# A change to a kernel

A Trainium2 kernel in raw Bass. Each change is traced through the code before it is run; then its result is given, and at the end why.

## The inputs

The reference program's inputs, by name, type and shape:

~~~text
L0_attn_x: float32 [16, 256, 128]
L0_attn_W_qkv: float32 [128, 384]
L0_attn_b_qkv: float32 [384]
L0_attn_W_out: float32 [128, 128]
L0_attn_b_out: float32 [128]
L0_ffn_ln1_g: float32 [128]
L0_ffn_ln1_b: float32 [128]
L0_ffn_attn_w: float32 [128, 128]
L0_ffn_ln2_g: float32 [128]
L0_ffn_ln2_b: float32 [128]
L0_ffn_gate_w: float32 [8, 128]
L0_ffn_gate_proj: float32 [8, 512, 128]
L0_ffn_up_proj: float32 [8, 512, 128]
L0_ffn_down_proj: float32 [8, 128, 512]
~~~

## The kernel

This version passes the check below. Parts that the changes do not touch are left out, as marked.

~~~python
import concourse.bass as bass
import concourse.mybir as mybir
from contextlib import ExitStack
import numpy as np
F32 = mybir.dt.float32
F32R = mybir.dt.float32r
BF16 = mybir.dt.bfloat16
I32 = mybir.dt.int32
U32 = mybir.dt.uint32
ALU = mybir.AluOpType
ACT = mybir.ActivationFunctionType
AX = mybir.AxisListType
B, S, D = 16, 256, 128
P = 128
NT = S // P
T = B * S
E, TOPK, INTER = 8, 2, 512
NC = INTER // P
EPS = 1e-5
QSCALE = float(D) ** -0.5
C_SHIFT, C_R, C_W, C_DST = D, D + 1, D + 2, D + 3
ROW = D + 4
REGION = T + P
PAD_ROW = E * REGION
X_ROWS = PAD_ROW + P
Y_ROWS = T * TOPK
MOE_TILES = T * TOPK // P + E - 1
TOKEN_TILES = T // P
RES = D // 2
A_COLS = D + 2 * E
GROUPS = B // 2
GT = 2 * NT
CHUNKS = 8
SLOTS = 8
LAST = GROUPS - 1
LAST_FROM = SLOTS * (LAST - 1)
LAST_SLOTS = MOE_TILES - LAST_FROM
FILL = 5
STEADY = CHUNKS * FILL
TILE_FROM = STEADY
def plan_of(i):
    return min(i // SLOTS + 1, LAST)
X_LOADS = [(0, 2), (2, 4), (4, 8), (8, 12), (12, 16)]
X_LOAD_OF = {b: i for i, (lo, hi) in enumerate(X_LOADS) for b in range(lo, hi)}
WQ, WK = 0, 128
BQ, BK, BV, G1, B1, G2, B2 = range(256, 263)
NPAR_A = 263
WVT, WO, BOUT, AW, GW = 263, 391, 519, 647, 775
NPAR = 783
C_ID, C_TRI, C_ONE, C_IOTA8, C_BASE, C_SLOT, C_CUM = 0, 128, 256, 384, 392, 400, 424
NCON = C_CUM + E * E
def constants():
    c = np.zeros((P, NCON), np.float32)
    c[:, C_ID:C_ID + P] = np.eye(P)
    c[:, C_TRI:C_TRI + P] = np.triu(np.ones((P, P)), 1)
    c[:, C_ONE:C_ONE + P] = 1.0
    c[:, C_IOTA8:C_IOTA8 + E] = np.arange(E)
    c[:, C_BASE:C_BASE + E] = np.arange(E) * REGION
    c[:, C_SLOT:C_SLOT + LAST_SLOTS] = np.arange(LAST_SLOTS) * P
    c[:, C_CUM:C_CUM + E * E] = np.tril(np.ones((E, E))).reshape(-1)
    return c
def destinations():
    p = np.arange(P)[:, None, None]
    t = np.arange(TOKEN_TILES)[None, :, None]
    d = (p + P * t) * TOPK + np.arange(TOPK)[None, None, :]
    fill = Y_ROWS + np.arange(P)[:, None]
    return np.concatenate([d.reshape(P, -1), fill], axis=1).astype(np.int32)
NDST = TOKEN_TILES * TOPK + 1
RING = 4
NWR = 4
NXT = 3
XR = 12
def block_kernel(nc, x, xt, par, con, dst, weights, out):
    w_v = weights.rearrange("p (j n) -> p j n", j=3)
    out_v = out.rearrange("b (t p) d -> b p t d", p=P)
    expert_rows = nc.dram_tensor("expert_rows", [X_ROWS, ROW], F32, kind="Internal").ap()
    moe_rows = nc.dram_tensor("moe_rows", [Y_ROWS, D], F32, kind="Internal").ap()
    moe_v = moe_rows.rearrange("(b t p k) d -> b p t (k d)", p=P, k=TOPK, t=NT)
    with ExitStack() as ctx:
        def sb(name, shape, dt=F32):
            return ctx.enter_context(nc.sbuf_tensor(name, shape, dt))
        def ring(name, shape, dt=F32, n=2):
            return [sb(f"{name}{i}", shape, dt) for i in range(n)]
        def sem(name):
            return ctx.enter_context(nc.semaphore(name))
# ... lines 86 to 101 left out
        bias = sb("bias", [P, D])
# ... lines 103 to 106 left out
        mhalf = sb("mhalf", [P, 2 * GT])
        xT = ring("xT", [P, 2, S], n=NXT)
        xs = sb("xs", [P, B, NT, D])
# ... lines 110 to 114 left out
        probT = ring("probT", [P, NT, S])
# ... lines 116 to 141 left out
        place = sb("place", [P, TOKEN_TILES, TOPK], I32)
# ... lines 143 to 163 left out
        NW = E * INTER
        WP = NW // B
        w_raw = ring("w_raw", [P, 2, WP], n=NWR)
        w_hi = sb("w_hi", [P, 2, NW], F32R)
        w_lo = sb("w_lo", [P, 2, NW], F32R)
# ... lines 169 to 172 left out
        t_hi = ring("t_hi", [P, P], F32R)
        t_lo = ring("t_lo", [P, P], F32R)
        th = ring("th", [P, INTER])
        hid = ring("hid", [P, INTER])
        hidT = ring("hidT", [P, INTER])
        ysb = ring("ysb", [P, D], n=RING)
        yin = [a[:, :, :].rearrange("p j n -> p (j n)").rearrange("p (t k d) -> p t k d", t=NT, k=TOPK) for a in w_raw]
        st3 = sb("st3", [P, NT, 6])
        mv3 = ring("mv3", [P, NT, 2])
        var3 = ring("var3", [P, NT])
        rs3 = ring("rs3", [P, NT])
        shift3 = ring("shift3", [P, NT])
        xs_flat = xs[:, :, :, :].rearrange("p b t d -> p (b t d)")
        xs_tile = lambda g: xs[:, g // NT, g % NT, :]
        banks = [ctx.enter_context(nc.psum_tensor(f"bank{i}", [P, 512], F32)) for i in range(8)]
        side = lambda b: 1 if b % 2 and b < 2 * FILL else 0
        in_qp, in_s, in_vo = [banks[1], banks[0]], [banks[3], banks[2]], [banks[5], banks[4]]
        in_nr = banks[7]
        ps_q = lambda b: in_qp[side(b)][:, 0:256]
        ps_k = lambda b: in_qp[side(b)][:, 256:512]
        ps_p = lambda b: in_qp[side(b)][:, :]
# ... lines 194 to 202 left out
        def tiles(g):
            return slice(GT * g, GT * g + GT)
        FREE = LAST_FROM
# ... lines 206 to 211 left out
        ps_z = lambda b: banks[b % 8][:, 0:NT * D].rearrange("p (t d) -> p t d", t=NT)
        ident = const[:, C_ID:C_ID + P]
        names = ("para_in par_in con_in dst_in wd_in cast_done wvo_ps wvo_copied biasv_ps bias_done "
# ... lines 215 to 219 left out
                 "a_ps h_done st2_done mv2_done v2_done r2_done c_shift_done "
                 "za_done zb_done zc_done lg_done "
                 "top_done topi_done onehot_done member_done gap_done ex_done exp2_done wts_done "
                 "t_ps slots_done picked_done place_done base_done base_init res_done named_init "
                 "plan_step ends_done plan_done fill_ready fill_done dup_done cr_done whi_done wlo_done "
                 "tn_done xr_ps t32_done thi_done tlo_done g_ps u_ps th_done ga_done hid_done hT_ps hT_sb y_ps ysb_done "
                 "z_done st3_done mv3_done var3_done rs3_done shift3_done o_done").split()
        sm = {n: sem(n) for n in names}
        def sems(name, n=2):
            return [sem(f"{name}{i}") for i in range(n)]
        xt_in, x_in = sems("xt_in", NXT), sems("x_in", len(X_LOADS))
        w_in, sent = sems("w_in", NWR), sems("sent", GROUPS)
        xr_in, y_sent, y_in, o_sent = sems("xr_in", RING), sems("y_sent", RING), sems("y_in", RING), sems("o_sent", RING)
        block = ctx.enter_context(nc.Block())
        def turn(i, n=RING, per=16):
            return per * (i // n + 1)
        def at(q, r):
            g, left = divmod(q - r - CHUNKS // 2, CHUNKS)
            return g if left == 0 and 0 <= g < GROUPS else None
        def second(q, r):
            g = at(q, r)
            return g if g is not None and g >= FILL else None
        def tile(q, stage):
            i = q - TILE_FROM - stage
            return i if 0 <= i < MOE_TILES else None
        ALL = TILE_FROM + MOE_TILES + 7
        def straight_steps(step, n_items, depth):
            for s in range(n_items + depth):
                step(s, lambda lag, s=s: 0 <= s - lag < n_items)
        @block.sync
        def _(sp):
            def load_x(i):
                lo, hi = X_LOADS[i]
                sp.dma_start(xs[:, lo:hi, :, :], x[:, lo:hi, :, :]).then_inc(x_in[i], 16)
            def load_xt(g):
                if g >= NXT:
                    sp.wait_ge(sm["v_ps"], 2 * (g - NXT) + 2)
                sp.dma_start(xT[g % NXT][:, :, :], xt[:, 2 * g:2 * g + 2, :]).then_inc(xt_in[g % NXT], 16)
            sp.dma_start(params[:, 0:NPAR_A], par[:, 0:NPAR_A]).then_inc(sm["para_in"], 16)
            def load_piece(i):
                if i >= NWR:
                    sp.wait_ge(sm["wlo_done"], i - NWR + 1)
                sp.dma_start(w_raw[i % NWR][:, :, :], w_v[:, 0:2, i * WP:(i + 1) * WP]).then_inc(w_in[i % NWR], 16)
            load_xt(0)
            sp.dma_start(params[:, NPAR_A:NPAR], par[:, NPAR_A:NPAR]).then_inc(sm["par_in"], 16)
            sp.dma_start(const[:, :], con).then_inc(sm["con_in"], 16)
            load_piece(0)
            load_piece(1)
            load_xt(1)
            load_x(0)
            sp.dma_start(dests[:, :], dst).then_inc(sm["dst_in"], 16)
            for i in range(2, 7):
                load_piece(i)
# ... lines 273 to 282 left out
            for i in range(4):
                cs = slice(i * NW // 4, (i + 1) * NW // 4)
                sp.dma_start(wd[:, cs], w_v[:, 2, cs]).then_inc(sm["wd_in"], 16)
            sp.wait_ge(sm["fill_ready"], 3)
            sp.dma_start(expert_rows[PAD_ROW:PAD_ROW + P, :], fill[:, :]).then_inc(sm["fill_done"], 16)
            load_xt(5)
            FILL_FROM = CHUNKS * LAST + 25
            for q in range(TILE_FROM - 2, ALL):
# ... lines 291 to 295 left out
                for e in range(E):
                    if q == FILL_FROM + e // 2:
                        if e == 0:
                            sp.wait_ge(sm["ends_done"], 1)
                        end = sp.value_load(fill_at[0:1, e:e + 1], min_val=0, max_val=X_ROWS - P)
                        sp.dma_start(expert_rows[bass.ds(end, P), :], fill[:, :]).then_inc(sm["fill_done"], 16)
                i = tile(q, -2)
                if i is not None:
                    k = plan_of(i)
                    if i % SLOTS == 0 and i <= LAST_FROM:
                        for g in range(k + 1) if k == 1 else (k,):
                            sp.wait_ge(sent[g], 16 * GT * TOPK)
                        sp.wait_ge(sm["plan_done"], 2 * k)
                    if i == LAST_FROM:
                        sp.wait_ge(sm["fill_done"], 16 * (E + 1))
                    at_row = sp.value_load(rowoff[0:1, i:i + 1], min_val=0, max_val=X_ROWS - P)
                    if i >= RING:
                        sp.wait_ge(sm["tn_done"], i - RING + 1)
                    if i >= XR:
                        sp.wait_ge(y_sent[i % RING], turn(i - XR))
                    sp.dma_start(xrow[i % XR][:, :], expert_rows[bass.ds(at_row, P), :]).then_inc(xr_in[i % RING], 16)
            for r in range(RING):
                sp.wait_ge(y_sent[r], 16 * len(range(r, MOE_TILES, RING)))
            for b in range(B):
                if b >= RING:
                    sp.wait_ge(sm["z_done"], b - RING + 1)
                sp.dma_start(yin[b % RING][:, :, :, :].rearrange("p t k d -> p t (k d)"), moe_v[b]
                             ).then_inc(y_in[b % RING], 16)
        @block.tensor
        def _(pe):
            mm = nc.tensor.matmul
            def tok(t):
                return slice(t * P, (t + 1) * P)
            def xt_of(b):
                return xT[b // 2 % NXT][:, b % 2, :]
            def qk(b):
                pe.wait_ge(xt_in[b // 2 % NXT], turn(b // 2, NXT))
                if b >= 2:
                    pe.wait_ge(sm["pT_sb"], b - 1 if b < 2 * FILL else b)
                if b == 1:
                    pe.wait_ge(sm["wvo_copied"], 1)
                mm(ps_q(b), params[:, WQ:WQ + D], xt_of(b), start=True, stop=True)
                mm(ps_k(b), params[:, WK:WK + D], xt_of(b), start=True, stop=True).then_inc(sm["k_ps"], 1)
            def values(b):
                if b == 0:
# ... lines 341 to 344 left out
                if b >= 2:
                    pe.wait_ge(sm["y_done"], NT * (b - 1 if b < 2 * FILL else b))
                if b >= 2 * FILL:
                    pe.wait_ge(sm["zb_done"], b - 2 if b % 2 else b - 3)
                mm(ps_v(b), ones[:, :], bias_split[:, :, :], start=True, stop=False)
                for t in range(NT):
                    last = mm(ps_v(b)[:, t, :], xt_of(b)[:, tok(t)], wvo[:, :], start=False, stop=(t == NT - 1))
                last.then_inc(sm["v_ps"], 1)
            def scores(b):
                pe.wait_ge(sm["q_sb"], 2 * b + 2)
                if b >= 2:
                    pe.wait_ge(sm["prob_done"], NT * (b - 1 if b < 2 * FILL else b))
                for t in range(NT):
                    last = mm(ps_s(b)[:, t * S:(t + 1) * S], qT[b % 2][:, tok(t)], kT[b % 2][:, :], start=True, stop=True)
                last.then_inc(sm["s_ps"], 1)
            def turn_prob(b):
                pe.wait_ge(sm["prob_done"], NT * b + NT)
                for kt in range(NT):
                    for t in range(NT):
                        last = nc.tensor.transpose(ps_p(b)[:, kt * S + t * P:kt * S + (t + 1) * P],
                                                   prob[b % 2][:, t, kt * P:(kt + 1) * P], ident)
                last.then_inc(sm["pT_ps"], 1)
            def context(b):
                pe.wait_ge(sm["pT_sb"], b + 1)
                pe.wait_ge(sm["v_sb"], b + 1)
                for t in range(NT):
                    for kt in range(NT):
                        last = mm(ps_o(b)[:, t, :], probT[b % 2][:, kt, tok(t)],
                                  vo[b % 2][:, kt, 0:D + 1], start=(kt == 0), stop=(kt == NT - 1))
                last.then_inc(sm["o_ps"], 1)
            def turn_n1(g):
                if g == 0:
                    pe.wait_ge(sm["wa_ready"], 1)
                elif g <= FILL - 2:
                    pe.wait_ge(sm["zb_done"], 2 * g)
                else:
                    pe.wait_ge(sm["base_done"], g)
                for j in range(GT):
                    pe.wait_ge(sm["x1_done"], GT * g + j + 1)
                    last = nc.tensor.transpose(ps_n[:, tok(j)], xs_tile(GT * g + j), ident)
                last.then_inc(sm["n1T_ps"], 1)
            def attn_w(b):
                g = b // 2
                pe.wait_ge(sm["n1T_sb"], g + 1)
                if b % 2 == 0 and 1 <= g < FILL - 2:
                    pe.wait_ge(sm["base_done"], g)
                if b % 2 == 0 and g >= FILL - 2:
                    pe.wait_ge(sm["y_done"], NT * min(2 * g + 3, B))
                for t in range(NT):
                    last = mm(ps_a(b)[:, t, :], nT[:, tok(b % 2 * NT + t)], wa[:, :], start=True, stop=True)
                last.then_inc(sm["a_ps"], 1)
            def rank(g):
                m = member[g % 2]
                pe.wait_ge(sm["member_done"], g + 1)
                pe.wait_ge(sm["zb_done"], 2 * g + 2)
                for t in range(GT):
                    for u in range(t):
                        mm(ps_r(g)[:, t, :], ones[:, :], m[:, u, :], start=(u == 0), stop=False)
                    mm(ps_r(g)[:, t, :], tri[:, :], m[:, t, :], start=(t == 0), stop=True)
                for t in range(GT):
                    last = mm(ps_t(g), ones[:, :], m[:, t, :], start=(t == 0), stop=(t == GT - 1))
                last.then_inc(sm["t_ps"], 1)
            gate_reg = pe.alloc_register("gate_at")
            down_reg = pe.alloc_register("down_at")
            def at_weights(reg):
                return pe.snap(reg).with_bounds(min_val=0, max_val=(E - 1) * INTER)
            def gate_up(w, j, bank, i2):
                mm(bank[:, :], t_hi[i2][:, :], w_hi[:, j, w], start=True, stop=False)
                mm(bank[:, :], t_hi[i2][:, :], w_lo[:, j, w], start=False, stop=False)
                return mm(bank[:, :], t_lo[i2][:, :], w_hi[:, j, w], start=False, stop=True)
            def experts(q):
                i = tile(q, 3)
                if i is not None:
                    w_gate = at_weights(gate_reg)
                    if i == 0:
                        pe.wait_ge(sm["wlo_done"], B)
                        pe.wait_ge(sm["pT_sb"], 2 * FILL)
                        pe.wait_ge(sm["prob_done"], 2 * FILL * NT)
                    pe.wait_ge(sm["tlo_done"], i + 1)
                    two_ago = i - 2 if i >= FREE + 2 else i - 1
                    if two_ago >= 0:
                        pe.wait_ge(sm["ga_done"], two_ago + 1)
                    gate_up(bass.ds(w_gate, INTER), 0, ps_g(i), i % 2).then_inc(sm["g_ps"], 1)
                    if two_ago >= 0:
                        pe.wait_ge(sm["hid_done"], two_ago + 1)
                    gate_up(bass.ds(w_gate, INTER), 1, ps_u(i), i % 2).then_inc(sm["u_ps"], 1)
                i = tile(q, 2)
                if i is not None:
                    if i % SLOTS == 0 and i <= LAST_FROM:
                        pe.wait_ge(sm["plan_done"], 2 * plan_of(i))
                    pe.reg_load(gate_reg, woff[0:1, i:i + 1])
                i = tile(q, 5)
                if i is not None:
                    pe.reg_load(down_reg, woff[0:1, i:i + 1])
                i = tile(q, 4)
                if i is not None:
                    pe.wait_ge(sm["hid_done"], i + 1)
                    if i == 0:
                        pe.wait_ge(sm["y_done"], 2 * FILL * NT)
                    two_ago = i - 2 if i >= FREE + 2 else i - 1
                    if two_ago >= 0:
                        pe.wait_ge(sm["hT_sb"], two_ago + 1)
                    for c in range(NC):
                        last = nc.tensor.transpose(ps_h(i)[:, c * P:(c + 1) * P],
                                                   hid[i % 2][:, c * P:(c + 1) * P], ident)
                    last.then_inc(sm["hT_ps"], 1)
                i = tile(q, 5)
                if i is not None:
                    w = at_weights(down_reg)
                    if i == 0:
                        pe.wait_ge(sm["wd_in"], 64)
                    pe.wait_ge(sm["hT_sb"], i + 1)
                    if i >= 1:
                        pe.wait_ge(sm["ysb_done"], i)
                    pe.wait_ge(sm["t32_done"], min(i + 4, MOE_TILES))
                    for c in range(NC):
                        last = mm(ps_y, hidT[i % 2][:, c * P:(c + 1) * P],
                                  wd[:, bass.ds(w + c * P, P)], start=(c == 0), stop=(c == NC - 1))
                    last.then_inc(sm["y_ps"], 1)
                i = tile(q, 1)
                if i is not None:
                    pe.wait_ge(sm["tn_done"], i + 1)
                    if i == 0:
                        pe.wait_ge(sm["base_done"], FILL - 2)
                    else:
                        pe.wait_ge(sm["t32_done"], i)
                    nc.tensor.transpose(ps_x, tn[i % 2][:, :], ident).then_inc(sm["xr_ps"], 1)
# ... lines 472 to 591 left out
            for q in range(STEADY, ALL):
                experts(q)
                front(q)
            pe.wait_ge(sm["res_done"], 2 * TOKEN_TILES)
            pe.wait_ge(sm["ysb_done"], MOE_TILES)
            for b in range(B):
                if b >= 8:
                    pe.wait_ge(sm["o_done"], NT * (b - 7))
                pe.wait_ge(y_in[b % RING], turn(b))
                mm(ps_z(b), ident, xs[:, b, :, :], start=True, stop=False)
                mm(ps_z(b), ident, yin[b % RING][:, :, 0, :], start=False, stop=False)
                mm(ps_z(b), ident, yin[b % RING][:, :, 1, :], start=False, stop=True).then_inc(sm["z_done"], 1)
        @block.scalar
        def _(act):
            A = nc.scalar.activation
            col = lambda c: params[:, c:c + 1]
            flat = lambda a: a[:, :, :].rearrange("p t d -> p (t d)")
            act.wait_ge(sm["para_in"], 16)
            nc.scalar.mul(bq_s[:, :], col(BQ), QSCALE).then_inc(sm["bq_ready"], 1)
            act.wait_ge(sm["bq_ready"], 1)
            def query_key(b):
                act.wait_ge(sm["k_ps"], b + 1)
                if b >= 2:
                    act.wait_ge(sm["s_ps"], b - 1)
                A(qT[b % 2][:, :], ps_q(b), ACT.Identity, bias=bq_s[:, :], scale=QSCALE).then_inc(sm["q_sb"], 1)
                A(kT[b % 2][:, :], ps_k(b), ACT.Identity, bias=col(BK)).then_inc(sm["q_sb"], 1)
            def values(b):
                act.wait_ge(sm["v_ps"], b + 1)
                if b >= 2:
                    act.wait_ge(sm["o_ps"], b - 1)
                elif b == 0:
                    act.wait_ge(sm["vo_ones"], 2)
                A(vo[b % 2][:, :, 0:D], ps_v(b), ACT.Copy).then_inc(sm["v_sb"], 1)
            def softmax(b):
                act.wait_ge(sm["max_done"], b + 1)
                if b >= 2:
                    act.wait_ge(sm["pT_ps"], b - 1)
                for t in range(NT):
                    A(prob[b % 2][:, t, :], ps_s(b)[:, t * S:(t + 1) * S], ACT.Exp,
                      bias=negmax[b % 2][:, t:t + 1]).then_inc(sm["prob_done"], 1)
            def prob_turned(b):
                act.wait_ge(sm["pT_ps"], b + 1)
                if b >= 2:
                    act.wait_ge(sm["o_ps"], b - 1)
                A(flat(probT[b % 2]), ps_p(b), ACT.Copy).then_inc(sm["pT_sb"], 1)
            def x1(g, j):
                act.wait_ge(sm["r0_done"], g + 1)
                act.wait_ge(sm["shift0_done"], g + 1)
                at = xs_tile(GT * g + j)
                A(at, at, ACT.Identity, bias=shift0[g % 2][:, j:j + 1], scale=r0[g % 2][:, 0, j:j + 1]
                  ).then_inc(sm["x1_done"], 1)
            def n1_turned(g):
                act.wait_ge(sm["n1T_ps"], g + 1)
                if g >= 1:
                    act.wait_ge(sm["a_ps"], 2 * g)
                A(nT[:, :], ps_n, ACT.Copy).then_inc(sm["n1T_sb"], 1)
            def second_copy(g):
                act.wait_ge(sm["h_done"], tiles(g).stop)
                A(rows[:, tiles(g), 1, 0:D], rows[:, tiles(g), 0, 0:D], ACT.Copy).then_inc(sm["dup_done"], 1)
            def gap_exp(g):
                act.wait_ge(sm["gap_done"], g + 1)
                if g >= 2:
                    act.wait_ge(sm["wts_done"], 2 * (g - 1))
                A(ex[g % 2][:, :], gap[g % 2][:, :], ACT.Exp).then_inc(sm["ex_done"], 1)
            def experts(q):
                i = tile(q, 6)
                if i is not None:
                    act.wait_ge(sm["y_ps"], i + 1)
                    act.wait_ge(sm["xr_ps"], min(i + 5, MOE_TILES))
                    if i >= RING:
                        act.wait_ge(y_sent[i % RING], turn(i) - 16)
                    A(ysb[i % RING][:, :], ps_y, ACT.Copy, scale=xrow[i % XR][:, C_W:C_W + 1]
                      ).then_inc(sm["ysb_done"], 1)
                i = tile(q, 2)
                if i is not None:
                    act.wait_ge(sm["xr_ps"], i + 1)
                    if i >= 2:
                        act.wait_ge(sm["tlo_done"], i - 1)
                    A(t32[i % 2][:, :], ps_x, ACT.Identity, bias=col(B2), scale=col(G2)).then_inc(sm["t32_done"], 1)
                i = tile(q, 3)
                if i is not None:
                    act.wait_ge(sm["g_ps"], i + 1)
                    if i >= 2:
                        act.wait_ge(sm["ga_done"], i - 1)
                    A(th[i % 2][:, :], ps_g(i)[:, :], ACT.Tanh, scale=0.5).then_inc(sm["th_done"], 1)
                i = tile(q, 0)
                if i is not None:
                    act.wait_ge(xr_in[i % RING], turn(i))
                    if i >= 2:
                        act.wait_ge(sm["xr_ps"], i - 1)
                    A(tn[i % 2][:, :], xrow[i % XR][:, 0:D], ACT.Identity, bias=xrow[i % XR][:, C_SHIFT:C_SHIFT + 1],
                      scale=xrow[i % XR][:, C_R:C_R + 1]).then_inc(sm["tn_done"], 1)
                i = tile(q, 4)
                if i is not None:
                    act.wait_ge(sm["hT_ps"], i + 1)
                    if i >= 2:
                        act.wait_ge(sm["y_ps"], i - 1)
                    A(hidT[i % 2][:, :], ps_h(i)[:, :], ACT.Copy).then_inc(sm["hT_sb"], 1)
            def early(q):
                g = at(q, 18)
                if g is not None:
                    gap_exp(g)
                g = at(q, 12)
                if g is not None:
                    x1(g, 2)
                    x1(g, 3)
                g = at(q, 13)
                if g is not None:
                    n1_turned(g)
            def late(q):
                g = at(q, 0)
                if g is not None:
                    query_key(2 * g)
                g = at(q, 16)
                if g is not None:
                    second_copy(g)
                g = at(q, 2)
                if g is not None:
                    softmax(2 * g)
                g = at(q, 3)
                if g is not None:
                    prob_turned(2 * g)
                    values(2 * g)
                g = at(q, 11)
                if g is not None:
                    x1(g, 0)
                    x1(g, 1)
                g = second(q, 4)
                if g is not None:
                    query_key(2 * g + 1)
                g = second(q, 6)
                if g is not None:
                    softmax(2 * g + 1)
                g = second(q, 7)
                if g is not None:
                    prob_turned(2 * g + 1)
                    values(2 * g + 1)
            def cast(i):
                act.wait_ge(w_in[i % NWR], turn(i, NWR))
                A(w_hi[:, :, i * WP:(i + 1) * WP], w_raw[i % NWR][:, :, :], ACT.Copy).then_inc(sm["whi_done"], 1)
# ... lines 732 to 812 left out
            x1(3, 0)
            x1(3, 1)
            for q in range(STEADY, ALL):
                early(q)
                experts(q)
                late(q)
            def finish(s, live):
                if live(1):
                    b = s - 1
                    act.wait_ge(sm["shift3_done"], b + 1)
                    act.wait_ge(sm["rs3_done"], b + 1)
                    for t in range(NT):
                        A(xs[:, b, t, :], ps_z(b)[:, t, :], ACT.Identity,
                          bias=shift3[b % 2][:, t:t + 1], scale=rs3[b % 2][:, t:t + 1]).then_inc(sm["o_done"], 1)
                    act.wait_ge(sm["o_done"], NT * b + NT)
                    act.dma_start(out_v[b], xs[:, b, :, :]).then_inc(o_sent[b % RING], 16)
            straight_steps(finish, B, 1)
            for i in range(RING):
                act.wait_ge(o_sent[i], 16 * (B // RING))
        @block.vector
        def _(dve):
            V = nc.vector
            dve.wait_ge(sm["para_in"], 16)
            V.tensor_copy(bv_wide[:, :], params[:, BV:BV + 1].to_broadcast([P, P])).then_inc(sm["wide_ready"], 1)
            V.tensor_scalar(b1_wide[:, :], params[:, B1:B1 + 1].to_broadcast([P, P]), 1.0 / D, None, ALU.mult
# ... lines 838 to 854 left out
            dve.wait_ge(sm["bias_done"], 1)
            V.tensor_copy(part_hi[:, :], bias[:, :]).then_inc(sm["bias_done"], 1)
            dve.wait_ge(sm["bias_done"], 2)
            V.tensor_tensor(rest[0][:, :], bias[:, :], part_hi[:, :], ALU.subtract).then_inc(sm["bias_done"], 1)
            dve.wait_ge(sm["bsplit_zero"], 1)
            V.tensor_copy(bias_split[0:1, :, :], part_hi[0:1, :].unsqueeze(1).to_broadcast([1, NT, D])
# ... lines 861 to 879 left out
            def largest(b):
                dve.wait_ge(sm["s_ps"], b + 1)
                if b >= 2:
                    dve.wait_ge(sm["prob_done"], NT * (b - 1))
                V.tensor_reduce(negmax[b % 2][:, :], ps_s(b).rearrange("p (t k) -> p t k", t=NT), AX.X, ALU.max,
                                negate=True).then_inc(sm["max_done"], 1)
# ... lines 886 to 900 left out
            def variances(g):
                dve.wait_ge(sm["mv0_done"], tiles(g).stop)
                if g >= 2:
                    dve.wait_ge(sm["r0_done"], g - 1)
                V.tensor_scalar(v0[g % 2][:, 0, :], mv0[g % 2][:, :, 1], EPS, None, ALU.add).then_inc(sm["v0_done"], 1)
                V.tensor_scalar(v0[g % 2][:, 1, :], mv0[g % 2][:, :, 1], 1.0 + EPS, EPS * EPS, ALU.mult, ALU.add
                                ).then_inc(sm["v0_done"], 1)
            def x1_scale(g):
                dve.wait_ge(sm["r0_done"], g + 1)
                V.tensor_tensor(sd0[:, :, :], v0[g % 2][:, :, :], r0[g % 2][:, :, :], ALU.mult).then_inc(sm["sd0_done"], 1)
                dve.wait_ge(sm["sd0_done"], g + 1)
                V.tensor_tensor(lift[:, :], sd0[:, 1, :], mv0[g % 2][:, :, 0], ALU.subtract).then_inc(sm["lift_done"], 1)
                V.tensor_tensor(ratio[g % 2][:, :], sd0[:, 0, :], r0[g % 2][:, 1, :], ALU.mult).then_inc(sm["ratio_done"], 1)
                dve.wait_ge(sm["lift_done"], g + 1)
                if g >= 2:
                    dve.wait_ge(sm["x1_done"], tiles(g - 2).stop)
                V.tensor_tensor(shift0[g % 2][:, :], lift[:, :], r0[g % 2][:, 0, :], ALU.mult).then_inc(sm["shift0_done"], 1)
# ... lines 918 to 937 left out
            def second_variance(g):
                dve.wait_ge(sm["mv2_done"], tiles(g).stop)
                if g >= 2:
                    dve.wait_ge(sm["r2_done"], g - 1)
                V.tensor_scalar(v2[g % 2][:, :], mv2[g % 2][:, :, 1], EPS, None, ALU.add).then_inc(sm["v2_done"], 1)
# ... lines 943 to 998 left out
            PLAN = 13
# ... lines 1000 to 1049 left out
            def experts(q):
                i = tile(q, 2)
                if i is not None:
                    dve.wait_ge(sm["t32_done"], i + 1)
                    if i >= 2:
                        dve.wait_ge(sm["u_ps"], i - 1)
                    V.tensor_copy(t_hi[i % 2][:, :], t32[i % 2][:, :]).then_inc(sm["thi_done"], 1)
                    dve.wait_ge(sm["thi_done"], i + 1)
                    V.tensor_tensor(t_lo[i % 2][:, :], t32[i % 2][:, :], t_hi[i % 2][:, :].bitcast(F32), ALU.subtract
                                    ).then_inc(sm["tlo_done"], 1)
                i = tile(q, 3)
                if i is not None:
                    dve.wait_ge(sm["th_done"], i + 1)
                    if i >= 2:
                        dve.wait_ge(sm["hT_ps"], i - 1)
                    V.scalar_tensor_tensor(hid[i % 2][:, :], th[i % 2][:, :], 1.0, ps_g(i)[:, :],
                                           ALU.add, ALU.mult).then_inc(sm["ga_done"], 1)
                    dve.wait_ge(sm["ga_done"], i + 1)
                    dve.wait_ge(sm["u_ps"], i + 1)
                    V.tensor_tensor(hid[i % 2][:, :], hid[i % 2][:, :], ps_u(i)[:, :], ALU.mult
                                    ).then_inc(sm["hid_done"], 1)
            def early(q):
                g = second(q, 9)
                if g is not None:
                    residual(2 * g + 1)
                    variances(g)
                g = at(q, 2)
                if g is not None:
                    largest(2 * g)
                g = at(q, 11)
                if g is not None:
                    x1_scale(g)
                g = second(q, 5)
                if g is not None:
                    residual(2 * g)
                g = second(q, 6)
                if g is not None:
                    largest(2 * g + 1)
                g = at(q, 14)
                if g is not None:
                    hidden(2 * g)
                g = at(q, 15)
                if g is not None:
                    hidden(2 * g + 1)
                    second_variance(g)
            def late(q):
                g = at(q, 16)
                if g is not None:
                    logits(g)
                g = at(q, 17)
                if g is not None:
                    choose(g)
                g = at(q, 19)
                if g is not None:
                    places(g)
                g = at(q, 20)
                if g is not None and g >= 1:
                    plan_tiles(g)
# ... lines 1108 to 1163 left out
            places(2)
            variances(4)
            for q in range(STEADY, ALL):
                early(q)
                experts(q)
                late(q)
            def finish(s, live):
                if live(0):
                    dve.wait_ge(sm["z_done"], s + 1)
                    for t in range(NT):
                        V.bn_stats(st3[:, t, :], ps_z(s)[:, t, :]).then_inc(sm["st3_done"], 1)
                    for t in range(NT):
                        dve.wait_ge(sm["st3_done"], NT * s + t + 1)
                        if s >= 2:
                            dve.wait_ge(sm["shift3_done"], s - 1)
                        V.bn_aggr(mv3[s % 2][:, t, :], st3[:, t, :]).then_inc(sm["mv3_done"], 1)
                    dve.wait_ge(sm["mv3_done"], NT * s + NT)
                    if s >= 2:
                        dve.wait_ge(sm["rs3_done"], s - 1)
                    V.tensor_scalar(var3[s % 2][:, :], mv3[s % 2][:, :, 1], EPS, None, ALU.add).then_inc(sm["var3_done"], 1)
                if live(1):
                    b = s - 1
                    dve.wait_ge(sm["rs3_done"], b + 1)
                    if b >= 2:
                        dve.wait_ge(sm["o_done"], NT * (b - 1))
                    V.scalar_tensor_tensor(shift3[b % 2][:, :], mv3[b % 2][:, :, 0], -1.0, rs3[b % 2][:, :],
                                           ALU.mult, ALU.mult).then_inc(sm["shift3_done"], 1)
            straight_steps(finish, B, 1)
        @block.gpsimd
        def _(pool):
            G = nc.gpsimd
            pool.wait_ge(sm["half_ready"], 1)
            last_row = pool.to_reg(Y_ROWS - 1)
            def send(g, i, k):
                G.indirect_dma_start(
                    out=expert_rows[:, :],
                    out_offset=bass.IndirectOffsetOnAxis(ap=place[:, i, k:k + 1], axis=0),
                    in_=rows[:, i, k, :], in_offset=None).then_inc(sent[g], 16)
            def experts(q):
                i = tile(q, 6)
                if i is not None:
                    pool.wait_ge(sm["ysb_done"], i + 1)
                    G.indirect_dma_start(
                        out=moe_rows[:, :],
                        out_offset=bass.IndirectOffsetOnAxis(ap=xrow[i % XR][:, C_DST:C_DST + 1].bitcast(I32), axis=0),
                        in_=ysb[i % RING][:, :], in_offset=None, bounds_check=last_row, oob_is_err=False
                    ).then_inc(y_sent[i % RING], 16)
                i = tile(q, 0)
                if i is not None and i < 2 * TOKEN_TILES:
                    pool.wait_ge(sm["h_done"], i // 2 + 1)
                    pool.wait_ge(sm["n1T_ps"], i // (2 * GT) + 1)
                    at_cols = slice(i % 2 * RES, i % 2 * RES + RES)
                    G.tensor_tensor(xs_tile(i // 2)[:, at_cols], xs_tile(i // 2)[:, at_cols], rows[:, i // 2, 0, at_cols],
                                    ALU.add).then_inc(sm["res_done"], 1)
            def first_root(g):
                pool.wait_ge(sm["v0_done"], 2 * g + 2)
                if g >= 2:
                    pool.wait_ge(sm["x1_done"], tiles(g - 2).stop)
                    pool.wait_ge(sm["shift0_done"], g - 1)
                G.tensor_tensor(r0[g % 2][:, :, :].rearrange("p a t -> p (a t)"),
                                v0[g % 2][:, :, :].rearrange("p a t -> p (a t)"), mhalf[:, :], ALU.pow
                                ).then_inc(sm["r0_done"], 1)
            def early(q):
                g = at(q, 10)
                if g is not None:
                    first_root(g)
            def send_rows(g, which):
                if which[0] == 0:
                    pool.wait_ge(sm["dest_ready"], 1)
                    pool.wait_ge(sm["c_shift_done"], g + 1)
                    pool.wait_ge(sm["cr_done"], g + 1)
                    pool.wait_ge(sm["dup_done"], g + 1)
                    pool.wait_ge(sm["place_done"], g + 1)
                    pool.wait_ge(sm["wts_done"], 2 * g + 2)
                for j in which:
                    send(g, GT * g + j // TOPK, j % TOPK)
            def second_root(g):
                pool.wait_ge(sm["v2_done"], g + 1)
                if g >= 2:
                    pool.wait_ge(sm["c_shift_done"], g - 1)
                    pool.wait_ge(sm["cr_done"], g - 1)
                    pool.wait_ge(sm["zc_done"], g - 1)
                G.tensor_tensor(r2[g % 2][:, :], v2[g % 2][:, :], mhalf[:, 0:GT], ALU.pow
                                ).then_inc(sm["r2_done"], 1)
            def late(q):
                for r, which in ((20, (0, 1, 2)), (21, (3, 4, 5)), (22, (6, 7))):
                    g = at(q, r)
                    if g is not None:
                        send_rows(g, which)
                g = at(q, 15)
                if g is not None:
                    second_root(g)
            def split(i):
                pool.wait_ge(sm["whi_done"], i + 1)
                cs = slice(i * WP, (i + 1) * WP)
                G.tensor_tensor(w_lo[:, :, cs], w_raw[i % NWR][:, :, :], w_hi[:, :, cs].bitcast(F32),
                                ALU.subtract).then_inc(sm["wlo_done"], 1)
# ... lines 1261 to 1285 left out
            second_root(2)
            first_root(3)
            for q in range(STEADY, ALL):
                early(q)
                experts(q)
                late(q)
            def finish(s, live):
                if live(1):
                    b = s - 1
                    pool.wait_ge(sm["var3_done"], b + 1)
                    if b >= 2:
                        pool.wait_ge(sm["o_done"], NT * (b - 1))
                    G.tensor_tensor(rs3[b % 2][:, :], var3[b % 2][:, :], mhalf[:, 0:NT], ALU.pow
                                    ).then_inc(sm["rs3_done"], 1)
            straight_steps(finish, B, 1)
def kernel(**inputs):
    import concourse.bacc as bacc
    from concourse.bass_utils import run_bass_kernel_spmd
    a = {n[3:]: np.asarray(v) for n, v in inputs.items()}
    wqkv, bqkv = a["attn_W_qkv"], a["attn_b_qkv"]
    cols = [bqkv[0:D], bqkv[D:2 * D], bqkv[2 * D:], a["ffn_ln1_g"], a["ffn_ln1_b"], a["ffn_ln2_g"], a["ffn_ln2_b"]]
    par = np.concatenate([wqkv[:, 0:2 * D], np.stack(cols, axis=1), wqkv[:, 2 * D:].T, a["attn_W_out"],
                          np.broadcast_to(a["attn_b_out"], (P, D)), a["ffn_attn_w"].T, a["ffn_gate_w"].T], axis=1)
    x = a["attn_x"]
    arrays = {
        "x": np.ascontiguousarray(x.reshape(B, NT, P, D).transpose(2, 0, 1, 3)),
        "xt": np.ascontiguousarray(x.transpose(2, 0, 1)),
        "par": np.ascontiguousarray(par),
        "con": constants(),
        "dst": destinations(),
        "weights": np.ascontiguousarray(np.concatenate([
            a["ffn_gate_proj"].reshape(E * INTER, D).T, a["ffn_up_proj"].reshape(E * INTER, D).T,
            a["ffn_down_proj"].reshape(E, D, NC, P).transpose(3, 0, 2, 1).reshape(P, E * INTER)], axis=1)),
    }
    nc = bacc.Bacc("TRN2", target_bir_lowering=False, num_devices=1)
    aps = {n: nc.dram_tensor(n, v.shape, mybir.dt.from_np(v.dtype), kind="ExternalInput").ap()
           for n, v in arrays.items()}
    out = nc.dram_tensor("out", (B, S, D), F32, kind="ExternalOutput").ap()
    block_kernel(nc, out=out, **aps)
    r = run_bass_kernel_spmd(nc, [arrays], core_ids=[0])
    return r.results[0]["out"]
~~~

## The check

Each version is built for the chip and then run in the instruction-level simulator with its race detector on. The run must end, and the outputs must be finite and agree with the reference within bounds. A version can fail by a data race, a semaphore race, a deadlock, NaN or inf, wrong values, a read of memory that it has not written, or a refusal by the build. The simulator fills memory that was never written with NaN and refuses most reads of bytes that still belong to an earlier tile.

## Change 1, to the kernel above

~~~diff
--- before.py
+++ after.py
@@ -61,8 +61,8 @@
     return c
 def destinations():
     p = np.arange(P)[:, None, None]
-    t = np.arange(TOKEN_TILES)[None, :, None]
-    d = (p + P * t) * TOPK + np.arange(TOPK)[None, None, :]
+    b, t = np.divmod(np.arange(TOKEN_TILES)[None, :, None], NT)
+    d = ((b * P + p) * NT + t) * TOPK + np.arange(TOPK)[None, None, :]
     fill = Y_ROWS + np.arange(P)[:, None]
     return np.concatenate([d.reshape(P, -1), fill], axis=1).astype(np.int32)
 NDST = TOKEN_TILES * TOPK + 1
@@ -72,10 +72,10 @@
 XR = 12
 def block_kernel(nc, x, xt, par, con, dst, weights, out):
     w_v = weights.rearrange("p (j n) -> p j n", j=3)
-    out_v = out.rearrange("b (t p) d -> b p t d", p=P)
+    out_v = out.rearrange("b (p t) d -> b p (t d)", p=P)
     expert_rows = nc.dram_tensor("expert_rows", [X_ROWS, ROW], F32, kind="Internal").ap()
     moe_rows = nc.dram_tensor("moe_rows", [Y_ROWS, D], F32, kind="Internal").ap()
-    moe_v = moe_rows.rearrange("(b t p k) d -> b p t (k d)", p=P, k=TOPK, t=NT)
+    moe_v = moe_rows.rearrange("(b p t k) d -> b p (t k d)", p=P, k=TOPK, t=NT)
     with ExitStack() as ctx:
         def sb(name, shape, dt=F32):
             return ctx.enter_context(nc.sbuf_tensor(name, shape, dt))
@@ -176,12 +176,14 @@
         hid = ring("hid", [P, INTER])
         hidT = ring("hidT", [P, INTER])
         ysb = ring("ysb", [P, D], n=RING)
-        yin = [a[:, :, :].rearrange("p j n -> p (j n)").rearrange("p (t k d) -> p t k d", t=NT, k=TOPK) for a in w_raw]
+        YB = NT * TOPK * D
+        yin = [w_lo[:, b * YB // NW, b * YB % NW:b * YB % NW + YB].bitcast(F32).rearrange(
+            "p (t k d) -> p t k d", t=NT, k=TOPK) for b in range(B)]
         st3 = sb("st3", [P, NT, 6])
-        mv3 = ring("mv3", [P, NT, 2])
-        var3 = ring("var3", [P, NT])
-        rs3 = ring("rs3", [P, NT])
-        shift3 = ring("shift3", [P, NT])
+        mv3 = ring("mv3", [P, GT, 2])
+        var3 = ring("var3", [P, GT])
+        rs3 = ring("rs3", [P, GT])
+        shift3 = ring("shift3", [P, GT])
         xs_flat = xs[:, :, :, :].rearrange("p b t d -> p (b t d)")
         xs_tile = lambda g: xs[:, g // NT, g % NT, :]
         banks = [ctx.enter_context(nc.psum_tensor(f"bank{i}", [P, 512], F32)) for i in range(8)]
@@ -223,13 +225,13 @@
                  "t_ps slots_done picked_done place_done base_done base_init res_done named_init "
                  "plan_step ends_done plan_done fill_ready fill_done dup_done cr_done whi_done wlo_done "
                  "tn_done xr_ps t32_done thi_done tlo_done g_ps u_ps th_done ga_done hid_done hT_ps hT_sb y_ps ysb_done "
-                 "z_done st3_done mv3_done var3_done rs3_done shift3_done o_done").split()
+                 "yadd_done z_done st3_done mv3_done var3_done rs3_done shift3_done o_done").split()
         sm = {n: sem(n) for n in names}
         def sems(name, n=2):
             return [sem(f"{name}{i}") for i in range(n)]
         xt_in, x_in = sems("xt_in", NXT), sems("x_in", len(X_LOADS))
         w_in, sent = sems("w_in", NWR), sems("sent", GROUPS)
-        xr_in, y_sent, y_in, o_sent = sems("xr_in", RING), sems("y_sent", RING), sems("y_in", RING), sems("o_sent", RING)
+        xr_in, y_sent, y_in, o_sent = sems("xr_in", RING), sems("y_sent", RING), sems("y_in", B), sems("o_sent", RING)
         block = ctx.enter_context(nc.Block())
         def turn(i, n=RING, per=16):
             return per * (i // n + 1)
@@ -243,9 +245,6 @@
             i = q - TILE_FROM - stage
             return i if 0 <= i < MOE_TILES else None
         ALL = TILE_FROM + MOE_TILES + 7
-        def straight_steps(step, n_items, depth):
-            for s in range(n_items + depth):
-                step(s, lambda lag, s=s: 0 <= s - lag < n_items)
         @block.sync
         def _(sp):
             def load_x(i):
@@ -317,10 +316,13 @@
             for r in range(RING):
                 sp.wait_ge(y_sent[r], 16 * len(range(r, MOE_TILES, RING)))
             for b in range(B):
-                if b >= RING:
-                    sp.wait_ge(sm["z_done"], b - RING + 1)
-                sp.dma_start(yin[b % RING][:, :, :, :].rearrange("p t k d -> p t (k d)"), moe_v[b]
-                             ).then_inc(y_in[b % RING], 16)
+                sp.dma_start(yin[b][:, :, :, :].rearrange("p t k d -> p (t k d)"), moe_v[b]
+                             ).then_inc(y_in[b], 16)
+            for b in range(B):
+                sp.wait_ge(sm["o_done"], NT * b + NT)
+                sp.dma_start(out_v[b], xs[:, b, :, :].rearrange("p t d -> p (t d)")).then_inc(o_sent[b % RING], 16)
+            for r in range(RING):
+                sp.wait_ge(o_sent[r], 16 * (B // RING))
         @block.tensor
         def _(pe):
             mm = nc.tensor.matmul
@@ -597,15 +599,18 @@
             for b in range(B):
                 if b >= 8:
                     pe.wait_ge(sm["o_done"], NT * (b - 7))
-                pe.wait_ge(y_in[b % RING], turn(b))
                 mm(ps_z(b), ident, xs[:, b, :, :], start=True, stop=False)
-                mm(ps_z(b), ident, yin[b % RING][:, :, 0, :], start=False, stop=False)
-                mm(ps_z(b), ident, yin[b % RING][:, :, 1, :], start=False, stop=True).then_inc(sm["z_done"], 1)
+                if b % 2:
+                    pe.wait_ge(y_in[b], 16)
+                    mm(ps_z(b), ident, yin[b][:, :, 1, :], start=False, stop=False)
+                else:
+                    pe.wait_ge(sm["yadd_done"], b // 2 + 1)
+                mm(ps_z(b), ident, yin[b][:, :, 0, :], start=False, stop=True).then_inc(sm["z_done"], 1)
         @block.scalar
         def _(act):
             A = nc.scalar.activation
             col = lambda c: params[:, c:c + 1]
-            flat = lambda a: a[:, :, :].rearrange("p t d -> p (t d)")
+            flat = lambda a: a.rearrange("p t d -> p (t d)")
             act.wait_ge(sm["para_in"], 16)
             nc.scalar.mul(bq_s[:, :], col(BQ), QSCALE).then_inc(sm["bq_ready"], 1)
             act.wait_ge(sm["bq_ready"], 1)
@@ -633,7 +638,7 @@
                 act.wait_ge(sm["pT_ps"], b + 1)
                 if b >= 2:
                     act.wait_ge(sm["o_ps"], b - 1)
-                A(flat(probT[b % 2]), ps_p(b), ACT.Copy).then_inc(sm["pT_sb"], 1)
+                A(flat(probT[b % 2][:, :, :]), ps_p(b), ACT.Copy).then_inc(sm["pT_sb"], 1)
             def x1(g, j):
                 act.wait_ge(sm["r0_done"], g + 1)
                 act.wait_ge(sm["shift0_done"], g + 1)
@@ -816,19 +821,13 @@
                 early(q)
                 experts(q)
                 late(q)
-            def finish(s, live):
-                if live(1):
-                    b = s - 1
-                    act.wait_ge(sm["shift3_done"], b + 1)
-                    act.wait_ge(sm["rs3_done"], b + 1)
-                    for t in range(NT):
-                        A(xs[:, b, t, :], ps_z(b)[:, t, :], ACT.Identity,
-                          bias=shift3[b % 2][:, t:t + 1], scale=rs3[b % 2][:, t:t + 1]).then_inc(sm["o_done"], 1)
-                    act.wait_ge(sm["o_done"], NT * b + NT)
-                    act.dma_start(out_v[b], xs[:, b, :, :]).then_inc(o_sent[b % RING], 16)
-            straight_steps(finish, B, 1)
-            for i in range(RING):
-                act.wait_ge(o_sent[i], 16 * (B // RING))
+            for g in range(GROUPS):
+                act.wait_ge(sm["shift3_done"], g + 1)
+                act.wait_ge(sm["rs3_done"], g + 1)
+                for j in range(GT):
+                    b, t = 2 * g + j // NT, j % NT
+                    A(xs[:, b, t, :], ps_z(b)[:, t, :], ACT.Identity,
+                      bias=shift3[g % 2][:, j:j + 1], scale=rs3[g % 2][:, j:j + 1]).then_inc(sm["o_done"], 1)
         @block.vector
         def _(dve):
             V = nc.vector
@@ -1167,28 +1166,30 @@
                 early(q)
                 experts(q)
                 late(q)
-            def finish(s, live):
-                if live(0):
-                    dve.wait_ge(sm["z_done"], s + 1)
-                    for t in range(NT):
-                        V.bn_stats(st3[:, t, :], ps_z(s)[:, t, :]).then_inc(sm["st3_done"], 1)
-                    for t in range(NT):
-                        dve.wait_ge(sm["st3_done"], NT * s + t + 1)
-                        if s >= 2:
-                            dve.wait_ge(sm["shift3_done"], s - 1)
-                        V.bn_aggr(mv3[s % 2][:, t, :], st3[:, t, :]).then_inc(sm["mv3_done"], 1)
-                    dve.wait_ge(sm["mv3_done"], NT * s + NT)
-                    if s >= 2:
-                        dve.wait_ge(sm["rs3_done"], s - 1)
-                    V.tensor_scalar(var3[s % 2][:, :], mv3[s % 2][:, :, 1], EPS, None, ALU.add).then_inc(sm["var3_done"], 1)
-                if live(1):
-                    b = s - 1
-                    dve.wait_ge(sm["rs3_done"], b + 1)
-                    if b >= 2:
-                        dve.wait_ge(sm["o_done"], NT * (b - 1))
-                    V.scalar_tensor_tensor(shift3[b % 2][:, :], mv3[b % 2][:, :, 0], -1.0, rs3[b % 2][:, :],
-                                           ALU.mult, ALU.mult).then_inc(sm["shift3_done"], 1)
-            straight_steps(finish, B, 1)
+            def last_shift(g):
+                dve.wait_ge(sm["rs3_done"], g + 1)
+                if g >= 2:
+                    dve.wait_ge(sm["o_done"], GT * (g - 1))
+                V.scalar_tensor_tensor(shift3[g % 2][:, :], mv3[g % 2][:, :, 0], -1.0, rs3[g % 2][:, :],
+                                       ALU.mult, ALU.mult).then_inc(sm["shift3_done"], 1)
+            for b in range(B):
+                g, i = b // 2, b % 2 * NT
+                dve.wait_ge(sm["z_done"], b + 1)
+                for t in range(NT):
+                    V.bn_stats(st3[:, t, :], ps_z(b)[:, t, :]).then_inc(sm["st3_done"], 1)
+                for t in range(NT):
+                    dve.wait_ge(sm["st3_done"], NT * b + t + 1)
+                    if g >= 2:
+                        dve.wait_ge(sm["shift3_done"], g - 1)
+                    V.bn_aggr(mv3[g % 2][:, i + t, :], st3[:, t, :]).then_inc(sm["mv3_done"], 1)
+                if b % 2:
+                    if g >= 1:
+                        last_shift(g - 1)
+                    dve.wait_ge(sm["mv3_done"], NT * b + NT)
+                    if g >= 2:
+                        dve.wait_ge(sm["rs3_done"], g - 1)
+                    V.tensor_scalar(var3[g % 2][:, :], mv3[g % 2][:, :, 1], EPS, None, ALU.add).then_inc(sm["var3_done"], 1)
+            last_shift(GROUPS - 1)
         @block.gpsimd
         def _(pool):
             G = nc.gpsimd
@@ -1246,7 +1247,7 @@
                 G.tensor_tensor(r2[g % 2][:, :], v2[g % 2][:, :], mhalf[:, 0:GT], ALU.pow
                                 ).then_inc(sm["r2_done"], 1)
             def late(q):
-                for r, which in ((20, (0, 1, 2)), (21, (3, 4, 5)), (22, (6, 7))):
+                for r, which in ((19, (0,)), (20, (1,)), (21, (2,)), (22, (3,)), (23, (4,)), (24, (5, 6)), (25, (7,))):
                     g = at(q, r)
                     if g is not None:
                         send_rows(g, which)
@@ -1289,15 +1290,17 @@
                 early(q)
                 experts(q)
                 late(q)
-            def finish(s, live):
-                if live(1):
-                    b = s - 1
-                    pool.wait_ge(sm["var3_done"], b + 1)
-                    if b >= 2:
-                        pool.wait_ge(sm["o_done"], NT * (b - 1))
-                    G.tensor_tensor(rs3[b % 2][:, :], var3[b % 2][:, :], mhalf[:, 0:NT], ALU.pow
+            for g in range(GROUPS + 2):
+                if g < GROUPS:
+                    pool.wait_ge(y_in[2 * g], 16)
+                    G.tensor_tensor(yin[2 * g][:, :, 0, :], yin[2 * g][:, :, 0, :], yin[2 * g][:, :, 1, :], ALU.add
+                                    ).then_inc(sm["yadd_done"], 1)
+                if g >= 2:
+                    pool.wait_ge(sm["var3_done"], g - 1)
+                    if g >= 4:
+                        pool.wait_ge(sm["o_done"], GT * (g - 3))
+                    G.tensor_tensor(rs3[g % 2][:, :], var3[g % 2][:, :], mhalf[:, 0:GT], ALU.pow
                                     ).then_inc(sm["rs3_done"], 1)
-            straight_steps(finish, B, 1)
 def kernel(**inputs):
     import concourse.bacc as bacc
     from concourse.bass_utils import run_bass_kernel_spmd
@@ -1308,8 +1311,8 @@
                           np.broadcast_to(a["attn_b_out"], (P, D)), a["ffn_attn_w"].T, a["ffn_gate_w"].T], axis=1)
     x = a["attn_x"]
     arrays = {
-        "x": np.ascontiguousarray(x.reshape(B, NT, P, D).transpose(2, 0, 1, 3)),
-        "xt": np.ascontiguousarray(x.transpose(2, 0, 1)),
+        "x": np.ascontiguousarray(x.reshape(B, P, NT, D).transpose(1, 0, 2, 3)),
+        "xt": np.ascontiguousarray(x.reshape(B, P, NT, D).transpose(3, 0, 2, 1).reshape(D, B, S)),
         "par": np.ascontiguousarray(par),
         "con": constants(),
         "dst": destinations(),
~~~

### Trace

1. Hunks in order.
 - `destinations()`: token rows renumbered to (b, p, t, k).
 - `out_v` and `moe_v` follow that order.
 - `yin`: moves from `w_raw` to 16 slices of `w_lo`.
 - `mv3`/`var3`/`rs3`/`shift3`: widen from NT to GT.
 - Semaphores: `yadd_done` is added and `y_in` grows to 16. `straight_steps` goes.
 - SP: loads all `yin` without ring waits and now stores `out`.
 - PE tail: two or three matmuls per b.
 - ACT tail: per group, with no DMA. `flat` takes an AP.
 - DVE and Pool tails: per group, and Pool adds pairs into `yin`.
 - Pool `late`: the send schedule goes from r = 20, 21, 22 to r = 19..25.
 - Host: `x` and `xt` are permuted.

2. Do the token orders agree? `xs[p,b,t]` is now token 2p+t. `xt` column t*128+p comes from `transpose(3, 0, 2, 1)`, so it is the same token. `dst` for tile b*2+t is `((b * P + p) * NT + t) * TOPK + k`, matching "(b p t k) d". The largest value is ((15*128+127)*2+1)*2+1 = 8191 = Y_ROWS-1. `out_v` uses (p t). The orders agree.

3. Does the new `yin` fit, and are its bytes free? YB = 512 and NW = 8*512 = 4096. b=0 gives [0, 0:512], b=7 gives [0, 3584:4096], and b=15 gives [1, 3584:4096]; all lie inside `w_lo`. Its last readers are the `gate_up` matmuls of the last tile. SP first waits on every `y_sent`, which follow `ysb_done`, `y_ps`, `hT_sb`, `hid_done` and `u_ps`. The overwrite is ordered. The bitcast keeps four-byte elements, and the Pool add touches SBUF only.

4. Tail, by hand. Pool g=0, 1, 2 adds yin[0], yin[2], yin[4], then waits `var3_done` 1, which DVE gives at b=1. DVE b=3 runs `last_shift(0)` on `rs3_done` 1, then writes var3(1). ACT group 0 raises `o_done` to 4, and PE b=8 needs only 2. In the middle, Pool g=4 needs `var3_done` 3 (b=5) and `o_done` 4. At the end, Pool g=9 needs `var3_done` 8 and `o_done` 24; group 5's shift is made at DVE b=13, so 24 arrives. No cycle appears.

5. Tail reuse: `mv3` for g=2 waits `shift3_done` 1, and `rs3` for g=2 waits `o_done` 4 on Pool. Each `y_in[b]` now carries one DMA. SP stores only after `o_done` 2b+2, which covers both ACT writes. `o_sent` ends at 64 per semaphore, and that is the value waited for. ACT's removed self-wait preceded a DMA that it no longer issues.

6. The send schedule. `at(q, r)` returns g when q - r - 4 = 8g. The steady loop is `for q in range(STEADY, ALL)` with STEADY = 40. For g=7, r=19..25 gives q=79..85, all inside the loop. For g=3, r=19 gives q=47. For g=1, r=25 gives q=37, so group 1 belongs wholly to the hand-written lead-in both before and after.

7. What of g=2? q = 16 + 4 + r = 20 + r. Before, r=20, 21, 22 gave q=40, 41, 42: all eight sends came from the loop. After, r=19 gives q=39, which the loop never visits. Entries r=20..25 give q=40..45 and send j=1..7. Does the lead-in issue j=0 instead? Lines 1261 to 1285 are left out, but no hunk changes them, and hunk offsets agree (1246 to 1247, 1289 to 1290). A `send_rows(2, ...)` there would have repeated a send that the old loop already made. It ends with explicit `second_root(2)`, which `late(35)` would perform, so the lead-in does not appear to run `late`; the old `late(39)` would do nothing anyway. So j=0 of group 2 is not sent.

8. First consequence: the waits hang on `if which[0] == 0`. For g=2 these are `dest_ready` 1, `place_done` 3, `dup_done` 3, `cr_done` 3, `c_shift_done` 3 and `wts_done` 6. They vanish with the missing entry. At q=40 Pool runs `send_rows(2, (1,))` with no wait, reading `place[:, 8, 1:2]` and `rows[:, 8, 1, :]`.

9. Does another Pool wait order those accesses? Before it come `second_root(2)` (`v2_done` 3, `c_shift_done` 1, `cr_done` 1, `zc_done` 1), `first_root(3)` (`v0_done` 8, `x1_done` 8, `shift0_done` 2) and `experts(40)` with `h_done` 1 and `n1T_ps` 1. None is `place_done` or `dup_done`. DVE's `places(2)` stands near the end of its lead-in, in front of `variances(4)`; `variances(3)`, which gives `v0_done` 8, is not printed there, and its place is left out. Nothing printed orders the write of `place`, or ACT's `second_copy(2)` into `rows`, before the indirect DMA. The Trainium skill's overview states that engines run independently and synchronise only through semaphores, so the queue gives no help. That is an unordered write and read in SBUF. If Pool runs ahead, the offset is an unwritten value.

10. Second consequence: `sent[2]` reaches 7*16 = 112. SP at tile i=8 has k=2 and waits `sent[2]` for 16*GT*TOPK = 16*4*2 = 128. That wait cannot be met, so the run would also hang. It lies at SP q=46, later than the unordered sends at q=40.

11. Other groups: for g=3 the r=19 wait set stands at q=47. Pool blocks there for DVE's `places(3)` of the same q. DVE inputs from Pool, such as `r0_done`, were issued earlier, and ACT's `y_sent` wait reaches four tiles back. No new cycle is visible.

12. Weighing: the tail rewrite closes. The faults are group 2's lost first send, which takes its guards away, and the short count that blocks SP. The unordered accesses to `place` and `rows` come first, so a data race is the forecast. A hang at SP's wait for 128 is the next likeliest report, and a read of unwritten offsets comes after that.

Verdict before the run: it fails with a data race (chance of passing: 5 in 100).

### Result

The version read memory that it had not written, or went out of bounds.

~~~text
RuntimeError: Attempt to read data for sbuf tensor place (id: 82) accessed memory that's uninitialized
~~~

## Trying a fix

Steps 7 to 9 found this fault: the `place` that the message calls uninitialized is read by `send_rows(2, (1,))` at q=40 without a `place_done` wait. Repair must supply group 2's send j=0 with its waits; Pool's lead-in keeps the new schedule whole.

~~~diff
--- before.py
+++ after.py
@@ -1287,4 +1287,5 @@
             second_root(2)
             first_root(3)
+            send_rows(2, (0,))
             for q in range(STEADY, ALL):
                 early(q)
~~~

The added call waits for `place_done` 3, `dup_done` 3 and the other guards before any group 2 send, and brings `sent[2]` to 8*16 = 128. It blocks Pool only one residual add earlier than the old `late(40)` did, so a cycle is unlikely. The larger risk is the tail, not reached before: at odd b, `bn_stats` rewrites `st3` with no wait for the preceding `bn_aggr`, though on one in-order engine. A pass is likelier. Chance of passing: 82 in 100.

The patched version failed with a data race.

~~~text
RaceCondition: Single-core race (core 0)
WRITE(st3) without proper synchronization with prior op READ(st3) which is DVE instruction #922, but this WRITE is only synchronized with DVE instructions through #921.
Prior Instruction I-10477 : DVE BNStatsAggregate wait:S[st3_done]>=1 out=[dt.float32@mv30_set:[[8, 128], [1, 2]]] in=[dt.float32@st3_set:[[12, 128], [1, 6]]]  update:S[mv3_done]++1
Current Instruction I-10481 : DVE BNStats wait:S[z_done]>=2 out=[dt.float32@st3_set:[[12, 128], [1, 6]]] in=[dt.float32@bank1_set:[[512, 128], [1, 128]]]  update:S[st3_done]++1
~~~

### A second try, on top of the first

The first fault is gone: the run now reaches the tail, where a race that it hid shows. The message names DVE's `BNStats` waiting `z_done` 2, hence b=1, writing `st3` while #922, a `BNStatsAggregate` of b=0, counts as unfinished; DVE is synchronized with itself only through #921. `st3` has one copy. The old `finish` waited for `mv3_done` at `NT * s + NT` in every item, so both aggregates had finished before the next `bn_stats`. Change 1 moved that wait under `if b % 2`, so it is missing after every even b; neither `z_done` 2 nor `st3_done` covers it. A repair can wait at odd b for `mv3_done` NT*b, the aggregates of b-1. At even b from 2 on, the wait that closes group g-1 already covers them.

~~~diff
--- before.py
+++ after.py
@@ -1175,4 +1175,6 @@
             for b in range(B):
                 g, i = b // 2, b % 2 * NT
+                if b % 2:
+                    dve.wait_ge(sm["mv3_done"], NT * b)
                 dve.wait_ge(sm["z_done"], b + 1)
                 for t in range(NT):
~~~

At odd b, `mv3_done` 2*b is reached by aggregates that DVE issued earlier, so the wait cannot close a cycle, and it orders their reads of `st3` before the rewrite. The other tail reuses have guards: `mv3` by `shift3_done`, `var3` by `rs3_done`, `rs3` and `shift3` by `o_done`. What remains is a fault later in the tail, such as Pool's add into `yin` or the stores, which no run has yet shown clean. Chance of passing: 88 in 100.

The patched version passed the check.

The passing run confirms both orders together; the `st3` wait alone, without the restored send, was not run, nor was the patched version on a chip. The first patch takes Pool's left-out lines 1261 to 1285 to hold no send of group 2; that is inferred, as in step 7, and the runs agree with it. The patch cures both faults and keeps the rest of the new schedule. It gives up two overlaps: Pool holds its residual add of q = 40 until group 2's guards are met, and DVE holds `bn_stats` at odd b for the aggregates before it.

## Why change 1 failed

`late` fires entry r for group g only at `q - r - 4 = 8g`, and its loop starts at `STEADY`; a send whose q falls before that has to stand in the lead-in. In the passing kernel `(20, (0, 1, 2))` put group 2's first send, and the guards under `if which[0] == 0`, on the loop's first q.

The second rule comes from the race report: a rewrite by a compute instruction must be ordered after the last reads of the same bytes, by a wait that counts them or something ordered after them or, on one engine, by an explicit drain; the check asks this between two DVE instructions too. The old `finish` had that wait for every b, because `var3` was made for every b.

A chip would fail with change 1 too (not run): if Pool runs ahead, rows are scattered by undefined offsets, and in any case SP's wait for 128 can never be met. The overview page of the Trainium skill says that engines synchronise only through semaphores. Whether a chip would show the `st3` race is not settled by the simulator's report.

The trace in hindsight. Steps 6 to 10 reach the first cause, and their counts hold. The slip is in step 12: "The unordered accesses to `place` and `rows` come first, so a data race is the forecast". Step 9 had already seen that "the offset is an unwritten value". `place` is `[P, TOKEN_TILES, TOPK]`, with its own columns for each token tile, so a read ahead of `places(2)` meets unwritten bytes. An unwritten read was therefore the likelier report.

Step 5 goes through the tail's reuse and omits `st3`, and step 12 then says "the tail rewrite closes". Step 4's hand run looked for cycles, and a missing wait makes none. The second run showed the race there. It was also the first to get past the missing send; the `sent[2]` shortage of step 10 never came to be reported.

To carry over. When a staged schedule entry moves, compute its q for each group against the loop's start and end, and check whether the lost entry carried the waits for the later ones. If the buffer's slots are written once and not reused, a read that runs ahead meets unwritten bytes rather than stale ones. When a wait moves under a condition, list every buffer whose reuse it also ordered, single-copy buffers of the same engine included.
